# A change to a kernel

A Trainium2 kernel in raw Bass. Each change is traced through the code before it is run; then its result is given, and at the end why.

## The inputs

From the reference program:

~~~python
kernel_name = 'mk_perceiver_d2_seqx_r8_659c73'
~~~

The reference program's inputs, by name, type and shape:

~~~text
x: float32 [128, 32, 128]
ctx_1024: float32 [128, 257, 128]
L0_xattn_qkv_w: float32 [384, 128]
L0_xattn_kv_y_w: float32 [256, 128]
L0_xattn_proj_w: float32 [128, 128]
L0_xattn_proj_b: float32 [128]
L0_xattn_q_norm_w: float32 [8]
L0_xattn_k_norm_w: float32 [8]
L0_attn_Wq: float32 [128, 128]
L0_attn_bq: float32 [128]
L0_attn_Wk: float32 [128, 128]
L0_attn_bk: float32 [128]
L0_attn_Wv: float32 [128, 128]
L0_attn_bv: float32 [128]
L0_attn_Wp: float32 [128, 128]
L0_attn_bp: float32 [128]
L0_attn_lambda_q1: float32 [8, 1, 8]
L0_attn_lambda_k1: float32 [8, 1, 8]
L0_attn_lambda_q2: float32 [8, 1, 8]
L0_attn_lambda_k2: float32 [8, 1, 8]
L0_ffn_gate_w: float32 [64, 128]
L0_ffn_w_gate: float32 [64, 96, 128]
L0_ffn_w_up: float32 [64, 96, 128]
L0_ffn_w_down: float32 [64, 128, 96]
L1_xattn_W_qa: float32 [8, 128, 128]
L1_xattn_b_qa: float32 [8, 128]
L1_xattn_W_ka: float32 [8, 128, 128]
L1_xattn_b_ka: float32 [8, 128]
L1_xattn_W_va: float32 [8, 128, 128]
L1_xattn_b_va: float32 [8, 128]
L1_xattn_W_qt: float32 [8, 128, 128]
L1_xattn_b_qt: float32 [8, 128]
L1_xattn_W_kt: float32 [8, 128, 128]
L1_xattn_b_kt: float32 [8, 128]
L1_xattn_W_vt: float32 [8, 128, 128]
L1_xattn_b_vt: float32 [8, 128]
L1_xattn_W_o: float32 [8, 128, 128]
L1_xattn_b_o: float32 [8, 128]
L1_xattn_W_ffn: float32 [8, 128, 128]
L1_xattn_b_ffn: float32 [8, 128]
L1_xattn_gamma: float32 [8, 128]
L1_xattn_beta: float32 [8, 128]
L1_xattn_gating_factor: float32 [8]
L1_attn_Wq: float32 [128, 128]
L1_attn_bq: float32 [128]
L1_attn_Wk: float32 [128, 128]
L1_attn_bk: float32 [128]
L1_attn_Wv: float32 [128, 128]
L1_attn_bv: float32 [128]
L1_attn_Wo: float32 [128, 128]
L1_attn_bo: float32 [128]
L1_ffn_ln1_g: float32 [128]
L1_ffn_ln1_b: float32 [128]
L1_ffn_w_qkv: float32 [128, 384]
L1_ffn_b_qkv: float32 [384]
L1_ffn_w_o: float32 [128, 128]
L1_ffn_b_o: float32 [128]
L1_ffn_ln2_g: float32 [128]
L1_ffn_ln2_b: float32 [128]
L1_ffn_gate_w: float32 [128, 8]
L1_ffn_gate_b: float32 [8]
L1_ffn_W1: float32 [8, 128, 512]
L1_ffn_b1: float32 [8, 512]
L1_ffn_W2: float32 [8, 512, 128]
L1_ffn_b2: float32 [8, 128]
~~~

## The kernel

This version passes the check below. Parts that the changes do not touch are left out, as marked.

~~~python
import concourse.bass as bass
from concourse import mybir
from contextlib import ExitStack
from concourse.alu_op_type import AluOpType as ALU
FP32 = mybir.dt.float32
FP32R = mybir.dt.float32r
ACT = mybir.ActivationFunctionType
AX = mybir.AxisListType
P = 128
B, N, D = 128, 32, 128
M = 257
BT = P // N
TILES = B // BT
# ... lines 14 to 29 left out
    at = 0
# ... lines 31 to 39 left out
    def __init__(self, sem, per=1, first=0):
        self.sem, self.per, self.first = sem, per, first
    def upto(self, tile, n=None):
        return tile * self.per + (self.per if n is None else n) + self.first
    def given(self, tile, n=None):
        value = self.upto(tile, n)
        return not isinstance(value, int) or value > 0
def bc(ap, shape):
    return ap.broadcast_to(list(shape))
def copy(pool, out, in_, one):
    for _ in in_.shape[2:]:
        one = one.unsqueeze(1)
# ... lines 52 to 70 left out
    act.activation(dst, log, ACT.Exp, scale=-0.5).then_inc(done.sem, 1)
def moments(dve, S, buf, slots, i, src, n="", after=None, each=True):
    stats, mean, rstd = buf
    mine = slice(slots[0][0], slots[-1][0] + 1)
# ... lines 75 to 79 left out
            dve.wait_ge(S["done"].sem, S["done"].upto(t - len(slots)))
# ... lines 81 to 84 left out
        ins = dve.bn_aggr(mean[:, s, :], stats[:, s, :])
    ins.then_inc(S["mean" + n].sem, 1)
def normalize(dve, S, buf, slots, i, src, dst, n=""):
# ... lines 88 to 94 left out
    ident, own4, quad = sh["ident"], sh["own4"], sh["quad"]
    H, HD = 16, 8
    G = H * N // P
    HG = H // G
    PAIR = SLOTS // 2
    STEPS = TILES // PAIR
    GW = HG * (HD + 1)
    def w(k):
        return W[:, SQUARES.index(cfg[k]), :]
# ... lines 104 to 108 left out
    S = signals(nc, prefix, "stats mean log rstd normed stats2 mean2 log2 rstd2 normed2 xT_turned xT qk_made q k "
                "kbd q_zeroed v_made vbd scored maxed shifted p inv p_turned pT mixed scaled biased o "
                "o_turned oT projected with_bias done:1:4")
# ... lines 112 to 118 left out
        def sb(name, *shape):
            return ctx.enter_context(nc.sbuf_tensor(f"{prefix}_{name}", [P, SLOTS, *shape], FP32))
# ... lines 121 to 123 left out
        xn, xT = sb("xn", D), sb("xT", D)
# ... lines 125 to 127 left out
        mx, inv = sb("mx", H), sb("inv", H)
        sub, prob = sb("sub", H, N), sb("prob", H, N)
        pT = sb("pT", G, P)
        o1, o2, oT, y1 = sb("o1", D), sb("o2", D), sb("oT", D), sb("y1", D)
# ... lines 132 to 181 left out
                        pe.wait_ge(S["oT"].sem, S["oT"].upto(t))
                    pe.transpose(ps[:, s, 0, 0:P], r.normed[:, t, :], ident).then_inc(R["turned"].sem, 1)
# ... lines 184 to 186 left out
                    pe.wait_ge(R["xT"].sem, R["xT"].upto(t))
# ... lines 188 to 191 left out
                pe.wait_ge(R["masked"].sem, R["masked"].upto(j))
# ... lines 193 to 202 left out
            def turn_x(slots):
                for s, t in slots:
                    pe.wait_ge(S["normed"].sem, S["normed"].upto(t))
                    pe.transpose(ps[:, s, 0, 0:P], xn[:, s, :], ident).then_inc(S["xT_turned"].sem, 1)
            def queries_and_keys(slots):
                for s, t in slots:
                    pe.wait_ge(S["xT"].sem, S["xT"].upto(t))
                    if S["with_bias"].given(t - SLOTS):
                        pe.wait_ge(S["with_bias"].sem, S["with_bias"].upto(t - SLOTS))
# ... lines 212 to 229 left out
                    mm.then_inc(S["scored"].sem, 1)
# ... lines 231 to 239 left out
                    pe.wait_ge(S["pT"].sem, S["pT"].upto(t))
# ... lines 241 to 246 left out
                    mm.then_inc(S["mixed"].sem, 1)
# ... lines 248 to 251 left out
            def project(slots):
                for s, t in slots:
                    pe.wait_ge(S["oT"].sem, S["oT"].upto(t))
                    pe.matmul(ps[:, s, 1, 3 * P:4 * P], oT[:, s, :], w("o"), start=True, stop=True)\
                        .then_inc(S["projected"].sem, 1)
# ... lines 257 to 312 left out
                        act.activation(xT[:, s, :], ps[:, s, 0, 0:P], ACT.Copy).then_inc(S["xT"].sem, 1)
# ... lines 314 to 320 left out
                    act.wait_ge(R["turned"].sem, R["turned"].upto(t))
                    if r.scale is None:
                        act.activation(r_xT[:, s, :], ps[:, s, 0, 0:P], ACT.Copy).then_inc(R["xT"].sem, 1)
                    else:
                        act.activation(r_xT[:, s, :], ps[:, s, 0, 0:P], ACT.Identity, bias=r.bias, scale=r.scale)\
                            .then_inc(R["xT"].sem, 1)
# ... lines 327 to 329 left out
                act.activation(exped[:, mine, :], shifted[:, mine, :], ACT.Exp).then_inc(R["exped"].sem, 1)
# ... lines 331 to 337 left out
                            act.wait_ge(S["scored"].sem, S["scored"].upto(t - SLOTS))
# ... lines 339 to 349 left out
            def exp(slots):
                for s, t in slots:
                    act.wait_ge(S["shifted"].sem, S["shifted"].upto(t))
                    act.activation(prob[:, s, :, :], sub[:, s, :, :], ACT.Exp, scale=float(HD) ** -0.5)\
                        .then_inc(S["p"].sem, 1)
            def keep_pT(slots):
                for s, t in slots:
                    act.wait_ge(S["p_turned"].sem, S["p_turned"].upto(t))
                    act.activation(pT[:, s, :, :], ps[:, s, 1, :].rearrange("p (g n) -> p g n", g=G), ACT.Copy)\
                        .then_inc(S["pT"].sem, 1)
            def keep_oT(slots):
                for s, t in slots:
                    act.wait_ge(S["o_turned"].sem, S["o_turned"].upto(t))
                    act.activation(oT[:, s, :], ps[:, s, 0, 2 * P:3 * P], ACT.Copy).then_inc(S["oT"].sem, 1)
# ... lines 364 to 407 left out
                    pool.wait_ge(S["with_bias"].sem, S["with_bias"].upto(t))
                    res = sh["acc"] if twice else x
                    pool.tensor_tensor(res[:, bass.ds(t, 1), :], res[:, bass.ds(t, 1), :], y1[:, s:s + 1, :],
                                       ALU.add).then_inc(S["done"].sem, 1)
# ... lines 412 to 438 left out
            dve.sem_inc(S["done"].sem, SLOTS)
# ... lines 440 to 452 left out
            def values(slots):
                for s, t in slots:
                    dve.wait_ge(S["v_made"].sem, S["v_made"].upto(t))
                    v = ps[:, s, 0, :].rearrange("p (b h d) -> p b h d", b=BT, h=H)
                    dve.tensor_tensor(vbd[:, s, :, :, 0:HD], v, bc(quad.unsqueeze(1).unsqueeze(3), (P, BT, H, HD)),
                                      ALU.mult).then_inc(S["vbd"].sem, 1)
            def maxima(slots):
                for s, t in slots:
                    dve.wait_ge(S["scored"].sem, S["scored"].upto(t))
                    sc = ps[:, s, 1, :].rearrange("p (h n) -> p h n", h=H)
                    dve.tensor_reduce(mx[:, s, :], sc, AX.X, ALU.max).then_inc(S["maxed"].sem, 1)
            def shift(slots):
                for s, t in slots:
                    dve.wait_ge(S["maxed"].sem, S["maxed"].upto(t))
# ... lines 467 to 471 left out
                    dve.wait_ge(S["mixed"].sem, S["mixed"].upto(t))
                    sums = ps[:, s, 0, 0:H * (HD + 1)].rearrange("p (h d) -> p h d", h=H)[:, :, HD:HD + 1]
                    dve.reciprocal(inv[:, s, :].unsqueeze(2), sums).then_inc(S["inv"].sem, 1)
                for s, t in slots:
                    dve.wait_ge(S["inv"].sem, S["inv"].upto(t))
# ... lines 477 to 491 left out
                    dve.wait_ge(S["projected"].sem, S["projected"].upto(t))
                    dve.wait_ge(S["done"].sem, S["done"].upto(t - SLOTS))
                    dve.tensor_tensor(y1[:, s, :], ps[:, s, 1, 3 * P:4 * P], row("bo"), ALU.add)\
                        .then_inc(S["with_bias"].sem, 1)
# ... lines 496 to 498 left out
                    dve.wait_ge(S["done"].sem, S["done"].upto(t))
# ... lines 500 to 526 left out
                    .then_inc(R["masked"].sem, 1)
# ... lines 528 to 536 left out
                dve.wait_ge(R["masked"].sem, R["masked"].upto(j))
# ... lines 538 to 556 left out
                dve.wait_ge(R["exped"].sem, R["exped"].upto(j))
                dve.tensor_tensor(kept[:, mine, :], mask, exped[:, mine, :], ALU.mult).then_inc(R["kept"].sem, 1)
                dve.tensor_reduce(total[:, mine, :], exped[:, mine, :], AX.X, ALU.add).then_inc(R["total"].sem, 1)
                dve.wait_ge(R["kept"].sem, R["kept"].upto(j))
# ... lines 561 to 568 left out
                dve.reciprocal(rinv[:, mine, :], den[:, mine, :]).then_inc(R["inv"].sem, 1)
                dve.wait_ge(R["inv"].sem, R["inv"].upto(j))
# ... lines 571 to 582 left out
                    dve.wait_ge(S["with_bias"].sem, S["with_bias"].upto(t))
                    dve.tensor_tensor(res[:, t, :], res[:, t, :], y1[:, s, :], ALU.add).then_inc(S["done"].sem, 1)
# ... lines 585 to 647 left out
    exped = sh["lambda_exped"]
# ... lines 649 to 668 left out
    ident, quad, pick, batch, same8 = sh["ident"], sh["quad"], sh["pick"], sh["batch"], sh["same8"]
    H, HD, G, HG = 16, 8, 4, 4
# ... lines 671 to 673 left out
    UN = 2 * BT
    GW = HG * HD
    def w(k):
        return W[:, SQUARES.index(k), :]
# ... lines 678 to 681 left out
    S = signals(nc, "x", f"k_made:{BT} k_squared:{BT} k_kept:{BT} kss:{BT} k_log:{BT} k_root:{BT} k:{BT} v_made:{BT} v:{BT} "
                f"kx_in:{BT} scored:{BT} maxed:{UN} exped:{UN} kept:{UN} turned:{UN} pT:{UN} mixed:{BT} "
                "stats mean log rstd normed xT_turned xT qk_made qk_squared qk_kept qkss qk_log qk_root qkn own_q "
                "q_wide own_made own_kept vx px_turned pxT mixed_all inv maskinv last_scaled spread spread_last masked halved "
                "summed o_made o_parts oT projected with_bias done")
    ctx_in = [Signal(nc.alloc_semaphore(name=f"x_ctx_in{s}"), 16) for s in range(2)]
    with ExitStack() as ctx:
        def sb(name, *shape):
            return ctx.enter_context(nc.sbuf_tensor(f"x_{name}", [P, *shape], FP32))
# ... lines 691 to 694 left out
        xn, xT = sb("xn", D), sb("xT", D)
# ... lines 696 to 722 left out
        def ahead(t, s, b, n, nxt):
            if b + n < BT:
                return t, s, b + n
            return (t + 1, 1 - s, b + n - BT) if nxt else None
# ... lines 727 to 739 left out
        def ctx_wait(eng, t, s):
            eng.wait_ge(ctx_in[s].sem, (t - s) * 8 + 16)
# ... lines 742 to 820 left out
            def turn_x(t):
                pe.wait_ge(S["normed"].sem, S["normed"].upto(t))
                pe.transpose(ps_x[:, 0:P], xn[:, :], ident).then_inc(S["xT_turned"].sem, 1)
# ... lines 824 to 843 left out
            def project(t):
                pe.wait_ge(S["oT"].sem, S["oT"].upto(t))
                pe.matmul(ps_y[:, 0:D], oT[:, 2, :, :], w("x_o"), start=True, stop=True)\
                    .then_inc(S["projected"].sem, 1)
# ... lines 848 to 946 left out
            def norm_x(t):
                inverse_root(act, S["mean"], S["log"], S["rstd"], t, mean[:, 1:2], logv[:, :], rstd[:, :], 1.0,
                             sh["eps_ln"])
            def keep_xT(t):
                act.wait_ge(S["xT_turned"].sem, S["xT_turned"].upto(t))
                act.activation(xT[:, :], ps_x[:, 0:P], ACT.Copy).then_inc(S["xT"].sem, 1)
# ... lines 953 to 1182 left out
            def invert(t, s):
                dve.wait_ge(S["exped"].sem, S["exped"].upto(t))
                if S["maskinv"].given(t - 1):
                    dve.wait_ge(S["maskinv"].sem, S["maskinv"].upto(t - 1))
                dve.reciprocal(inv[:, :, :], den[:, s, :, :]).then_inc(S["inv"].sem, 1)
# ... lines 1188 to 1258 left out
def cross_attention_two(nc, sh, d):
    x, W, cols, rows = sh["x"], sh["W"], sh["cols"], sh["rows"]
    ident, quad, pick, acc = sh["ident"], sh["quad"], sh["pick"], sh["acc"]
    H, HD, G, HG = 8, 16, 2, 4
    MC = 2
    ML = MC * P
    UN = 2 * BT
    GW = HG * HD
    def w(k):
        return W[:, SQUARES.index(k), :]
# ... lines 1269 to 1277 stand in the diff
    ctx_in = [Signal(nc.alloc_semaphore(name=f"y_ctx_in{s}"), 16) for s in range(2)]
    with ExitStack() as ctx:
        def sb(name, *shape, p=P, dt=FP32):
            return ctx.enter_context(nc.sbuf_tensor(f"y_{name}", [p, *shape], dt))
# ... lines 1282 to 1284 left out
        SPLIT = SQUARES.index("y_ka")
# ... lines 1286 to 1289 left out
        gate, mask = sb("gate", 4), sb("mask", HG)
        ka, kt, ka_sin, kt_sin = sb("ka", 2, M), sb("kt", 2, M), sb("ka_sin", M), sb("kt_sin", M)
# ... lines 1292 to 1295 left out
        wide = sb("wide", 2, 2, BT, HG, N)
        KB = 2 * BT
        last, vlb, vl = sb("last", 2, KB), sb("vlb", D, p=KB), sb("vl", 2, BT, D, p=KB)
        of_kind, of_batch, bias_l = sb("of_kind", 2, p=KB), sb("of_batch", BT, p=KB), sb("bias_l", D, p=KB)
        mx, den = sb("mx", 2), sb("den", 2, BT, G)
# ... lines 1301 to 1307 stand in the diff
        ps_t = ctx.enter_context(nc.psum_tensor("y_ps_t", [P, WIDE], FP32))
        ps_o = ctx.enter_context(nc.psum_tensor("y_ps_o", [P, BT, D], FP32))
# ... lines 1310 to 1315 stand in the diff
            tile(1, 1)
# ... lines 1317 to 1335 left out
        def w_parts(first, last=None):
            at, to = SQUARES.index(first) - SPLIT, SQUARES.index(last or first) - SPLIT + 1
# ... lines 1338 to 1340 left out
        def ctx_wait(eng, t, s):
            eng.wait_ge(ctx_in[s].sem, (t - s) * 8 + 16)
        @block.tensor
        def _(pe):
            def scores(t, s, u):
# ... lines 1346 to 1353 left out
                for k in range(2):
                    mine = slice(k * GW, (k + 1) * GW)
# ... lines 1356 to 1358 left out
            def turn(t, s, u):
                p = u % 2
                pe.wait_ge(S["exped"].sem, S["exped"].upto(t, u + 1))
                if u == 0:
                    if S["plT"].given(t - 1):
                        pe.wait_ge(S["plT"].sem, S["plT"].upto(t - 1))
                else:
                    pe.wait_ge(S["pT"].sem, S["pT"].upto(t, u))
                for g in range(2):
                    for c in range(MC):
# ... lines 1369 to 1387 stand in the diff
                pe.wait_ge(S["pT"].sem, S["pT"].upto(t))
                for p in range(G):
                    mm = pe.transpose(ps_t[0:KB, p * P:(p + 1) * P], pl[:, s, p, :, :], ident)
                mm.then_inc(S["pl_turned"].sem, 1)
# ... lines 1392 to 1401 stand in the diff
                products(pe, ps_x[:, 0:EVEN], w_parts("y_ka"), ctx_parts(s, j))
                products(pe, ps_y[:, 0:EVEN], w_parts("y_kas"), ctx_parts(s, j))\
                    .then_inc(S["ka_made"].sem, 1)
            def keys_t(t, s, j):
                pe.wait_ge(S["ka_parts"].sem, S["ka_parts"].upto(t, j + 1))
                products(pe, ps_x[:, 0:EVEN], w_parts("y_kt"), ctx_parts(s, j))
                products(pe, ps_y[:, 0:EVEN], w_parts("y_kts"), ctx_parts(s, j))\
                    .then_inc(S["kt_made"].sem, 1)
            def values(t, s, j):
# ... lines 1411 to 1415 left out
            def turn_x(t):
                pe.wait_ge(S["normed"].sem, S["normed"].upto(t))
                pe.transpose(ps_y[:, 0:P], xn[:, :], ident).then_inc(S["xT_turned"].sem, 1)
            def own_q(t):
                pe.wait_ge(S["xT"].sem, S["xT"].upto(t))
                for k, name in enumerate(("y_qa", "y_qt", "y_qas", "y_qts")):
                    mm = pe.matmul(ps_y[:, k * P:(k + 1) * P], w(name), xT[:, :], start=True, stop=True)
                mm.then_inc(S["q_made"].sem, 1)
            def last_values(t, s):
                pe.wait_ge(S["last_kept"].sem, S["last_kept"].upto(t))
                pe.matmul(ps_y[0:KB, P:2 * P], last[:, 0, :], w("y_va"), start=True, stop=False)
# ... lines 1427 to 1439 stand in the diff
                own_q(0)
                ctx_wait(pe, 0, 0)
                pe.wait_ge(S["q_parts"].sem, S["q_parts"].upto(0))
                last_values(0, 0)
                pe.wait_ge(S["vl_biased"].sem, S["vl_biased"].upto(0))
                keys_a(0, 0, 0)
                keys_t(0, 0, 0)
# ... lines 1447 to 1533 stand in the diff
        def _(act):
            def exp(t, s, u):
                b, p = divmod(u, 2)
                act.wait_ge(S["maxed"].sem, S["maxed"].upto(t, u + 1))
                if S["turned"].given(t, u - 1):
                    act.wait_ge(S["turned"].sem, S["turned"].upto(t, u - 1))
                if S["kept"].given(t, u - 1):
                    act.wait_ge(S["kept"].sem, S["kept"].upto(t, u - 1))
                if u == 0:
                    if S["inv"].given(t - 2):
                        act.wait_ge(S["inv"].sem, S["inv"].upto(t - 2))
                ins = act.activation(prob[:, p, :, :], ps_s[:, 2 * p:2 * p + 2, 0:M], ACT.Exp, bias=mx[:, p:p + 1],
                                     accum_out=den[:, s, b, p:p + 1])
# ... lines 1547 to 1554 stand in the diff
                inverse_root(act, S["mean"], S["log"], S["rstd"], t, mean[:, 1:2], logv[:, :], rstd[:, :], 1.0,
                             sh["eps_ln"])
            def keep_xT(t):
                act.wait_ge(S["xT_turned"].sem, S["xT_turned"].upto(t))
                act.activation(xT[:, :], ps_y[:, 0:P], ACT.Copy).then_inc(S["xT"].sem, 1)
            def keep_last(t):
# ... lines 1561 to 1569 stand in the diff
                    if S["v_made"].given(t - 2):
                        act.wait_ge(S["v_made"].sem, S["v_made"].upto(t - 2))
                act.activation(ctx_hi[:, s, b, 0:M], ctxT[:, s, b, :], ACT.Copy).then_inc(S["ctx_rounded"].sem, 1)
            def start():
                for b in range(BT):
                    round_ctx(0, 0, b)
                act.wait_ge(S["gate_in"].sem, S["gate_in"].upto(0, 16))
# ... lines 1577 to 1608 stand in the diff
            return eng.tensor_tensor(wide[:, s, k, :, :, :], bc(some.unsqueeze(2), (P, BT, HG, N)),
                                     bc(mask[:, :].unsqueeze(1).unsqueeze(3), (P, BT, HG, N)), ALU.mult)
        @block.gpsimd
        def _(pool):
            def add_keys(name, dst, part, t, j):
                pool.wait_ge(S[name + "_parts"].sem, S[name + "_parts"].upto(t, j + 1))
                pool.tensor_tensor(dst[:, j % 2, :], dst[:, j % 2, :], part[:, :], ALU.add).then_inc(S[name].sem, 1)
            def keep(t, s, u):
                b, p = divmod(u, 2)
                pool.wait_ge(S["exped"].sem, S["exped"].upto(t, u + 1))
                if u == 0:
                    if S["pl_turned"].given(t - 2):
                        pool.wait_ge(S["pl_turned"].sem, S["pl_turned"].upto(t - 2))
# ... lines 1622 to 1641 stand in the diff
                    pool.wait_ge(S["last_made"].sem, S["last_made"].upto(t - 1))
                copy(pool, last[:, 0, 0:BT].unsqueeze(2), ctxT[:, s, :, ML:M], sh["one"])
                copy(pool, last[:, 1, BT:KB].unsqueeze(2), ctxT[:, s, :, ML:M], sh["one"])\
                    .then_inc(S["last_kept"].sem, 1)
            def split_ctx(t, s, b):
# ... lines 1647 to 1653 left out
            def pick_row(t, k):
# ... lines 1655 to 1666 left out
            def start():
# ... lines 1668 to 1673 left out
                for part in (ctx_hi, ctx_lo):
                    for s in range(2):
                        copy(pool, part[:, s, :, M:EVEN], sh["batch"].unsqueeze(2), sh["one"])
                for b in range(BT):
                    split_ctx(0, 0, b)
                pool.wait_ge(S["last_zeroed"].sem, S["last_zeroed"].upto(0))
# ... lines 1680 to 1716 stand in the diff
                tile(t, t % 2, prev=t > 0, nxt=t + 1 < TILES)
            add(TILES - 1)
        @block.vector
        def _(dve):
            def maximum(t, s, u):
# ... lines 1722 to 1727 left out
            def rotate(name, k, dst, part, t, j):
                dve.wait_ge(S[name + "_made"].sem, S[name + "_made"].upto(t, j + 1))
                if S["scored"].given(t, 2 * j - 2):
                    dve.wait_ge(S["scored"].sem, S["scored"].upto(t, 2 * j - 2))
                if S[name].given(t, j):
                    dve.wait_ge(S[name].sem, S[name].upto(t, j))
                dve.scalar_tensor_tensor(dst[:, j % 2, :], ps_x[:, 0:M], col("y_b" + name), cos, ALU.add, ALU.mult)
                dve.scalar_tensor_tensor(part[:, :], ps_y[:, 0:M], col("y_b" + name + "s"), sin, ALU.add, ALU.mult)\
# ... lines 1736 to 1743 stand in the diff
            def weigh(t, s):
# ... lines 1745 to 1750 left out
            def sum_rows(t):
# ... lines 1752 to 1756 left out
            def add_rows(t):
                dve.wait_ge(S["summed"].sem, S["summed"].upto(t))
                dve.tensor_tensor(x[:, bass.ds(t, 1), :], x[:, bass.ds(t, 1), :], summed[:, :].unsqueeze(1), ALU.add)\
                    .then_inc(S["gathered"].sem, 1)
            def moments(t):
# ... lines 1762 to 1768 left out
            def norm_x(t):
# ... lines 1770 to 1774 left out
            def rotate_own(t):
# ... lines 1776 to 1780 left out
                for k, name in enumerate(("y_bqa", "y_bqt")):
                    for dst, table, at, more in ((q, cos, k, ""), (q_sin, sin, 2 + k, "s")):
                        part = ps_y[:, at * P:(at + 1) * P].rearrange("p (b n) -> p b n", b=BT)
                        ins = dve.scalar_tensor_tensor(dst[:, k, :].rearrange("p (b n) -> p b n", b=BT), part,
# ... lines 1785 to 1787 left out
            def widen_a(t, s):
                dve.wait_ge(S["qa"].sem, S["qa"].upto(t))
                widen(dve, s, 0).then_inc(S["wide_a"].sem, 1)
            def keep_last_values(t, s):
                dve.wait_ge(S["last_made"].sem, S["last_made"].upto(t))
                if S["vl"].given(t - 1):
# ... lines 1794 to 1814 stand in the diff
                    dve.wait_ge(S["done"].sem, S["done"].upto(t - 1))
                dve.tensor_tensor(y[:, :], ps_y[:, 0:P], rows[:, ROWS.index("y_bo"), :], ALU.add)\
                    .then_inc(S["with_bias"].sem, 1)
            def start():
# ... lines 1819 to 1851 left out
                keep_values(0, 0, 0)
                weigh(1, 1)
                sum_rows(1)
# ... lines 1855 to 1896 stand in the diff
# ... lines 1897 to 1904 left out
def feed_forward(nc, sh):
# ... lines 1906 to 1908 left out
    with ExitStack() as ctx:
        def sb(name, *shape):
            return ctx.enter_context(nc.sbuf_tensor(f"z_{name}", [P, MANY, *shape], FP32))
        stats, mean, rstd, logv = sb("stats", 6), sb("mean", 2), sb("rstd", 1), sb("logv", 1)
        xn, xT, y1, y2 = sb("xn", D), sb("xT", D), sb("y1", D), sb("y2", D)
        ps = ctx.enter_context(nc.psum_tensor("z_ps", [P, MANY, WIDE], FP32))
# ... lines 1915 to 1927 left out
        def _(act):
            with act.Fori(0, TILES // MANY) as i:
# ... lines 1930 to 1932 left out
                for s, t in slots:
                    act.wait_ge(S["turned"].sem, S["turned"].upto(t))
                    act.activation(xT[:, s, :], ps[:, s, 0:P], ACT.Identity, bias=cols[:, b:b + 1],
                                   scale=cols[:, g:g + 1]).then_inc(S["xT"].sem, 1)
# ... lines 1937 to 1963 left out
LOWEST = -3e38
REGION = B * N + P
# ... lines 1966 to 1970 left out
LONG = D + 4
class Routing:
    def __init__(self, nc, ctx, sh, d, prefix, E, TOP, BLOCKS, LATE, xs, normed, gate_w, gate_b, share=None, idy=None, scale=None, bias=None):
        def sb(name, *shape, dt=FP32, p=P):
            return ctx.enter_context(nc.sbuf_tensor(f"{prefix}_{name}", [p, *shape], dt))
# ... lines 1976 to 2029 left out
        def sb(name, *shape, dt=FP32, p=P):
            return ctx.enter_context(nc.sbuf_tensor(f"{prefix}_{name}", [p, *shape], dt))
# ... lines 2032 to 2129 left out
        def sb(name, *shape, dt=FP32, p=P):
            return ctx.enter_context(nc.sbuf_tensor(f"f_{name}", [p, *shape], dt))
# ... lines 2132 to 2279 left out
    def sb(name, *shape):
        return ctx.enter_context(nc.sbuf_tensor(f"g_{name}", [P, *shape], FP32))
# ... lines 2282 to 2294 left out
        def sb(name, *shape, dt=FP32, p=P):
            return ctx.enter_context(nc.sbuf_tensor(f"g_{name}", [p, *shape], dt))
# ... lines 2297 to 2478 left out
        def sb(name, shape):
            return ctx.enter_context(nc.sbuf_tensor(name, shape, FP32))
# ... lines 2481 to 2631 left out
~~~

## The check

Each version is built for the chip and then run in the instruction-level simulator with its race detector on. The run must end, and the outputs must be finite and agree with the reference within bounds. A version can fail by a data race, a semaphore race, a deadlock, NaN or inf, wrong values, a read of memory that it has not written, or a refusal by the build. The simulator fills memory that was never written with NaN and refuses most reads of bytes that still belong to an earlier tile.

## Change 1, to the kernel above

~~~diff
--- before.py
+++ after.py
@@ -1269,9 +1269,9 @@
     def col(k):
         return cols[:, COLS.index(k):COLS.index(k) + 1]
     S = signals(nc, "y", f"ka_made:{BT} kt_made:{BT} ka_parts:{BT} kt_parts:{BT} ka:{BT} kt:{BT} v_made:{BT} v:{BT} "
-                f"scored:{UN} maxed:{UN} exped:{UN} kept:{UN} turned:{UN} pT:{UN} mixed:{UN} "
+                f"scored:{UN} maxed:{UN} exped:{UN} kept:{UN} turned:{UN} pT:{UN} mixed:{BT} "
                 "stats mean log rstd normed z_kept xT_turned xT q_made q_parts qa qt wide_a wide_t last_made "
-                "vl_biased vl pl_turned plT mixed_all inv maskinv masked o_made oT projected with_bias done "
+                "vl_biased vl pl_turned plT mixed_all inv maskinv spread o_made masked halved oT projected with_bias done "
                 "last_zeroed last_kept row_masks:3 w_rounded ctx_rounded:4 ctx_split:4 rope_in gate_in gate_exped gate:4 "
                 "weighed summed gathered")
     rows_in = [Signal(nc.alloc_semaphore(name=f"y_rows_in{s}"), 16 * TOP1) for s in range(2)]
@@ -1301,7 +1301,8 @@
         prob = sb("prob", 2, 2, M)
         pl = sb("pl", 2, G, 2, BT)
         pT, plT = sb("pT", 2, 2, MC, P), sb("plT", G, P, p=KB)
-        inv, maskinv, om, oT, y = sb("inv", BT, G), sb("maskinv", BT, G, HG), sb("om", BT, H, HD), sb("oT", P), sb("y", D)
+        inv, maskinv, om, oT, y = sb("inv", BT, G), sb("maskinv", BT, G, HG), sb("om", BT, H, HD), sb("oT", BT, N), sb("y", D)
+        own, half = sb("own", BT, HG, N), sb("half", BT, 2, N)
         picked, weighed, summed = sb("picked", 2, TOP1 * D), sb("weighed", TOP1, D), sb("summed", D)
         idy, w8, ys = sh["idy"], sh["w8"], d["ys"]
         ps_s = ctx.enter_context(nc.psum_tensor("y_ps_s", [P, 4, WIDE], FP32))
@@ -1310,6 +1311,11 @@
         ps_x = ctx.enter_context(nc.psum_tensor("y_ps_x", [P, WIDE], FP32))
         ps_y = ctx.enter_context(nc.psum_tensor("y_ps_y", [P, WIDE], FP32))
         block = ctx.enter_context(nc.Block())
+        SPARE = M + 3
+        def ahead(t, s, b, nxt):
+            if b + 1 < BT:
+                return t, s, b + 1
+            return (t + 1, 1 - s, 0) if nxt else None
         def run(eng, tile, start, finish):
             start()
             tile(0, 0, prev=False)
@@ -1369,19 +1375,19 @@
                         mm = pe.transpose(ps_t[:, (g * MC + c) * P:(g * MC + c + 1) * P],
                                           prob[:, p, g, c * P:(c + 1) * P], ident)
                 mm.then_inc(S["turned"].sem, 1)
-            def mix(t, s, u):
-                b, p = divmod(u, 2)
-                pe.wait_ge(S["pT"].sem, S["pT"].upto(t, u + 1))
+            def mix(t, s, b):
+                pe.wait_ge(S["pT"].sem, S["pT"].upto(t, 2 * b + 2))
                 pe.wait_ge(S["v"].sem, S["v"].upto(t, b + 1))
-                if u == 0:
+                if b == 0:
                     if S["masked"].given(t - 1):
                         pe.wait_ge(S["masked"].sem, S["masked"].upto(t - 1))
                 for g in range(2):
-                    at = p * GW
                     for c in range(MC):
-                        mm = pe.matmul(ps_o[:, b, at:at + GW], pT[:, u % 2, g, c, :],
-                                       v[:, b % 2, c, g * D + at:g * D + at + GW],
-                                       start=(u == 0 and g == 0 and c == 0), stop=False, skip_group_check=True)
+                        for p in range(G):
+                            mine = slice(p * GW, (p + 1) * GW)
+                            mm = pe.matmul(ps_o[mine, b, :], v[:, b % 2, c, g * D + p * GW:g * D + (p + 1) * GW],
+                                           pT[:, p, g, c, :], start=(b == 0 and g == 0 and c == 0), stop=False,
+                                           skip_group_check=True)
                 mm.then_inc(S["mixed"].sem, 1)
             def turn_last(t, s):
                 pe.wait_ge(S["kept"].sem, S["kept"].upto(t))
@@ -1392,10 +1398,11 @@
             def mix_last(t, s):
                 pe.wait_ge(S["vl"].sem, S["vl"].upto(t))
                 pe.wait_ge(S["plT"].sem, S["plT"].upto(t))
-                for p in range(G):
-                    at = slice(p * GW, (p + 1) * GW)
-                    mm = pe.matmul(ps_o[:, :, at], plT[:, p, :], vl[:, s, :, at], start=False, stop=True,
-                                   skip_group_check=True)
+                for b in range(BT):
+                    for p in range(G):
+                        mine = slice(p * GW, (p + 1) * GW)
+                        mm = pe.matmul(ps_o[mine, b, :], vl[:, s, b, mine], plT[:, p, :], start=False, stop=True,
+                                       skip_group_check=True)
                 mm.then_inc(S["mixed_all"].sem, 1)
             def keys_a(t, s, j):
                 pe.wait_ge(S["ctx_split"].sem, S["ctx_split"].upto(t, j + 1))
@@ -1427,13 +1434,15 @@
                 pe.matmul(ps_y[0:KB, P:2 * P], last[:, 1, :], w("y_vt"), start=False, stop=True)\
                     .then_inc(S["last_made"].sem, 1)
             def gather(t):
-                pe.wait_ge(S["masked"].sem, S["masked"].upto(t))
+                pe.wait_ge(S["spread"].sem, S["spread"].upto(t))
+                if S["masked"].given(t - 1):
+                    pe.wait_ge(S["masked"].sem, S["masked"].upto(t - 1))
                 for b in range(BT):
-                    mm = pe.matmul(ps_y[:, b * N:(b + 1) * N], om[:, b, :, :], pick, start=True, stop=True)
+                    mm = pe.matmul(ps_s[:, b, SPARE:SPARE + P], om[:, b, :, :], ident, start=True, stop=True)
                 mm.then_inc(S["o_made"].sem, 1)
             def project(t):
                 pe.wait_ge(S["oT"].sem, S["oT"].upto(t))
-                pe.matmul(ps_y[:, 0:P], oT[:, :], w("y_o"), start=True, stop=True)\
+                pe.matmul(ps_y[:, 0:P], oT[:, :, :], w("y_o"), start=True, stop=True)\
                     .then_inc(S["projected"].sem, 1)
             def start():
                 turn_x(0)
@@ -1447,87 +1456,54 @@
                 values(0, 0, 0)
             def tile(t, s, prev=True, nxt=True):
                 n = 1 - s
-                scores(t, s, 0)
-                scores(t, s, 1)
-                pe.wait_ge(S["v"].sem, S["v"].upto(t, 1))
-                if prev:
-                    if S["with_bias"].given(t - 2):
-                        pe.wait_ge(S["with_bias"].sem, S["with_bias"].upto(t - 2))
-                keys_a(t, s, 1)
-                if prev:
-                    mix(t - 1, n, UN - 2)
-                    turn(t - 1, n, UN - 1)
-                keys_t(t, s, 1)
-                if prev:
-                    mix(t - 1, n, UN - 1)
-                    turn_last(t - 1, n)
-                values(t, s, 1)
-                if nxt:
-                    turn_x(t + 1)
-                scores(t, s, 2)
-                scores(t, s, 3)
-                turn(t, s, 0)
-                pe.wait_ge(S["v"].sem, S["v"].upto(t, 2))
-                if nxt:
-                    pe.wait_ge(S["xT"].sem, S["xT"].upto(t + 1))
-                keys_a(t, s, 2)
-                if prev:
-                    mix_last(t - 1, n)
-                turn(t, s, 1)
-                keys_t(t, s, 2)
-                mix(t, s, 0)
-                mix(t, s, 1)
-                values(t, s, 2)
-                if prev:
-                    gather(t - 1)
-                turn(t, s, 2)
-                if nxt:
-                    if not isinstance(t, int) or t > 0:
-                        pe.wait_ge(S["oT"].sem, S["oT"].upto(t - 1))
-                    ctx_wait(pe, t + 1, n)
-                    last_values(t + 1, n)
-                scores(t, s, 4)
-                scores(t, s, 5)
-                pe.wait_ge(S["v"].sem, S["v"].upto(t, 3))
-                if prev:
-                    pe.wait_ge(S["oT"].sem, S["oT"].upto(t - 1))
-                if nxt:
-                    pe.wait_ge(S["vl_biased"].sem, S["vl_biased"].upto(t + 1))
-                keys_a(t, s, 3)
-                mix(t, s, 2)
-                turn(t, s, 3)
-                keys_t(t, s, 3)
-                mix(t, s, 3)
-                pe.wait_ge(S["kt_parts"].sem, S["kt_parts"].upto(t, 4))
-                if nxt:
-                    own_q(t + 1)
-                values(t, s, 3)
-                turn(t, s, 4)
-                scores(t, s, 6)
-                scores(t, s, 7)
-                pe.wait_ge(S["v"].sem, S["v"].upto(t, 4))
-                if nxt:
-                    pe.wait_ge(S["q_parts"].sem, S["q_parts"].upto(t + 1))
-                    keys_a(t + 1, n, 0)
-                mix(t, s, 4)
-                turn(t, s, 5)
-                if nxt:
-                    keys_t(t + 1, n, 0)
-                mix(t, s, 5)
-                if nxt:
-                    values(t + 1, n, 0)
-                turn(t, s, 6)
-                if prev:
-                    project(t - 1)
+                for b in range(BT):
+                    one = ahead(t, s, b, nxt)
+                    if one:
+                        pe.wait_ge(S["v"].sem, S["v"].upto(t, b + 1))
+                        if b == 0 and S["with_bias"].given(t - 2):
+                            pe.wait_ge(S["with_bias"].sem, S["with_bias"].upto(t - 2))
+                        if b == 2 and nxt:
+                            pe.wait_ge(S["xT"].sem, S["xT"].upto(t + 1))
+                            pe.wait_ge(S["vl_biased"].sem, S["vl_biased"].upto(t + 1))
+                        if b == 3:
+                            pe.wait_ge(S["q_parts"].sem, S["q_parts"].upto(t + 1))
+                        keys_a(*one)
+                    scores(t, s, 2 * b)
+                    scores(t, s, 2 * b + 1)
+                    if b:
+                        turn(t, s, 2 * b - 1)
+                    elif prev:
+                        turn(t - 1, n, UN - 1)
+                    if one:
+                        keys_t(*one)
+                    if b:
+                        mix(t, s, b - 1)
+                    elif prev:
+                        mix(t - 1, n, BT - 1)
+                        turn_last(t - 1, n)
+                    if b == 2 and nxt:
+                        pe.wait_ge(S["kt_parts"].sem, S["kt_parts"].upto(t, 4))
+                        own_q(t + 1)
+                    if one:
+                        values(*one)
+                    if b == 0 and prev:
+                        gather(t - 1)
+                        mix_last(t - 1, n)
+                    if b == 1 and nxt:
+                        turn_x(t + 1)
+                        ctx_wait(pe, t + 1, n)
+                        last_values(t + 1, n)
+                    if b == 3 and prev:
+                        project(t - 1)
+                    turn(t, s, 2 * b)
             def finish():
                 t, s = TILES - 1, 1
-                mix(t, s, UN - 2)
                 turn(t, s, UN - 1)
-                mix(t, s, UN - 1)
+                mix(t, s, BT - 1)
                 turn_last(t, s)
+                gather(t)
                 mix_last(t, s)
                 pe.wait_ge(S["with_bias"].sem, S["with_bias"].upto(t - 1))
-                gather(t)
                 project(t)
             run(pe, tile, start, finish)
         @block.scalar
@@ -1547,8 +1523,8 @@
                 ins.then_inc(S["exped"].sem, 1)
             def keep_pT(t, s, u):
                 act.wait_ge(S["turned"].sem, S["turned"].upto(t, u + 1))
-                if S["mixed"].given(t, u - 1):
-                    act.wait_ge(S["mixed"].sem, S["mixed"].upto(t, u - 1))
+                if S["mixed"].given(t, u // 2):
+                    act.wait_ge(S["mixed"].sem, S["mixed"].upto(t, u // 2))
                 act.activation(pT[:, u % 2, :, :, :], ps_t[:, :].rearrange("p (g c n) -> p g c n", g=2, c=MC),
                                ACT.Copy).then_inc(S["pT"].sem, 1)
             def norm_x(t):
@@ -1561,9 +1537,28 @@
                 act.wait_ge(S["pl_turned"].sem, S["pl_turned"].upto(t))
                 act.activation(plT[:, :, :], ps_t[0:KB, 0:G * P].rearrange("p (g n) -> p g n", g=G), ACT.Copy)\
                     .then_inc(S["plT"].sem, 1)
-            def keep_oT(t):
-                act.wait_ge(S["o_made"].sem, S["o_made"].upto(t))
-                act.activation(oT[:, :], ps_y[:, 0:P], ACT.Copy).then_inc(S["oT"].sem, 1)
+            def spread(t):
+                act.wait_ge(S["maskinv"].sem, S["maskinv"].upto(t))
+                if S["o_made"].given(t - 1):
+                    act.wait_ge(S["o_made"].sem, S["o_made"].upto(t - 1))
+                act.activation(om[:, :, :, :].rearrange("p b h d -> p (b h) d"),
+                               bc(maskinv[:, :, :, :].rearrange("p b g h -> p (b g h)").unsqueeze(2), (P, BT * H, HD)),
+                               ACT.Copy).then_inc(S["spread"].sem, 1)
+            def widen_t(t, s):
+                act.wait_ge(S["qa"].sem, S["qa"].upto(t))
+                if isinstance(t, int) and t == 0:
+                    act.wait_ge(S["gate"].sem, S["gate"].upto(0))
+                for h in range(HG):
+                    ins = act.activation(wide[:, s, 1, :, h, :], q[:, 1, :].rearrange("p (b n) -> p b n", b=BT), ACT.Copy,
+                                         scale=mask[:, h:h + 1])
+                ins.then_inc(S["wide_t"].sem, 1)
+            def spread_last_values(t, s):
+                act.wait_ge(S["vl_biased"].sem, S["vl_biased"].upto(t))
+                if S["mixed_all"].given(t - 2):
+                    act.wait_ge(S["mixed_all"].sem, S["mixed_all"].upto(t - 2))
+                for b in range(BT):
+                    ins = act.activation(vl[:, s, b, :], vlb[:, :], ACT.Copy, scale=of_batch[:, b:b + 1])
+                ins.then_inc(S["vl"].sem, 1)
             def round_ctx(t, s, b):
                 if b == 0:
                     ctx_wait(act, t, s)
@@ -1577,32 +1572,37 @@
                 act.activation(gate[:, 1:2], gate[:, 0:1], ACT.Exp, scale=-1.0).then_inc(S["gate_exped"].sem, 1)
                 norm_x(0)
                 keep_xT(0)
+                widen_t(0, 0)
+                spread_last_values(0, 0)
             def tile(t, s, prev=True, nxt=True):
                 n = 1 - s
-                exp(t, s, 0)
-                if prev:
-                    keep_pT(t - 1, n, UN - 1)
-                if nxt:
-                    norm_x(t + 1)
-                exp(t, s, 1)
-                if prev:
-                    keep_last(t - 1)
-                if nxt:
-                    keep_xT(t + 1)
-                    round_ctx(t + 1, n, 0)
-                keep_pT(t, s, 0)
-                for u in range(2, UN):
-                    exp(t, s, u)
-                    if nxt and u < 2 + BT - 1:
-                        round_ctx(t + 1, n, u - 1)
-                    if u == 3 and prev:
-                        keep_oT(t - 1)
-                    keep_pT(t, s, u - 1)
+                for b in range(BT):
+                    if b == 0 and prev:
+                        spread(t - 1)
+                    if b == 2 and nxt:
+                        keep_xT(t + 1)
+                    if b:
+                        keep_pT(t, s, 2 * b - 1)
+                    elif prev:
+                        keep_pT(t - 1, n, UN - 1)
+                    exp(t, s, 2 * b)
+                    exp(t, s, 2 * b + 1)
+                    if b == 0 and prev:
+                        keep_last(t - 1)
+                    if b == 0 and nxt:
+                        norm_x(t + 1)
+                    if b == 2 and nxt:
+                        spread_last_values(t + 1, n)
+                    if b == 3 and nxt:
+                        widen_t(t + 1, n)
+                    if nxt:
+                        round_ctx(t + 1, n, b)
+                    keep_pT(t, s, 2 * b)
             def finish():
                 t = TILES - 1
+                spread(t)
                 keep_pT(t, 1, UN - 1)
                 keep_last(t)
-                keep_oT(t)
             run(act, tile, start, finish)
         def widen(eng, s, k):
             some = q[:, k, :].rearrange("p (b n) -> p b n", b=BT)
@@ -1622,20 +1622,7 @@
                 copy(pool, pl[:, s, p, :, b:b + 1], prob[:, p, :, ML:M], sh["one"]).then_inc(S["kept"].sem, 1)
             def add_queries(t, s):
                 pool.wait_ge(S["q_parts"].sem, S["q_parts"].upto(t))
-                if S["wide_a"].given(t - 1):
-                    pool.wait_ge(S["wide_a"].sem, S["wide_a"].upto(t - 1))
                 pool.tensor_tensor(q[:, :, :], q[:, :, :], q_sin[:, :, :], ALU.add).then_inc(S["qa"].sem, 1)
-                pool.wait_ge(S["qa"].sem, S["qa"].upto(t))
-                if isinstance(t, int) and t == 0:
-                    pool.wait_ge(S["gate"].sem, S["gate"].upto(0))
-                widen(pool, s, 1).then_inc(S["wide_t"].sem, 1)
-            def spread_last_values(t, s):
-                pool.wait_ge(S["vl_biased"].sem, S["vl_biased"].upto(t))
-                if S["mixed_all"].given(t - 2):
-                    pool.wait_ge(S["mixed_all"].sem, S["mixed_all"].upto(t - 2))
-                pool.tensor_tensor(vl[:, s, :, :], bc(vlb[:, :].unsqueeze(1), (KB, BT, D)),
-                                   bc(of_batch[:, :].unsqueeze(2), (KB, BT, D)), ALU.mult)\
-                    .then_inc(S["vl"].sem, 1)
             def keep_last_keys(t, s):
                 ctx_wait(pool, t, s)
                 if S["last_made"].given(t - 1):
@@ -1680,37 +1667,33 @@
                 keep_last_keys(0, 0)
                 keep_z(0)
                 add_queries(0, 0)
-                spread_last_values(0, 0)
                 add_keys("ka", ka, ka_sin, 0, 0)
                 add_keys("kt", kt, kt_sin, 0, 0)
                 for k in range(TOP1):
                     pick_row(2, k)
             def tile(t, s, prev=True, nxt=True):
                 n = 1 - s
-                for u in range(UN):
-                    j, odd = divmod(u, 2)
-                    if j < 3 and odd:
-                        add_keys("kt", kt, kt_sin, t, j + 1)
-                    elif j < 3:
-                        add_keys("ka", ka, ka_sin, t, j + 1)
-                    elif nxt and not odd:
-                        add_keys("ka", ka, ka_sin, t + 1, 0)
-                    elif nxt:
-                        add_keys("kt", kt, kt_sin, t + 1, 0)
-                    keep(t, s, u)
-                    if u == 1 and nxt:
+                for b in range(BT):
+                    one = ahead(t, s, b, nxt)
+                    if one:
+                        add_keys("ka", ka, ka_sin, one[0], one[2])
+                    if t + 3 < TILES:
+                        pick_row(t + 3, 2 * b)
+                    keep(t, s, 2 * b)
+                    if one:
+                        add_keys("kt", kt, kt_sin, one[0], one[2])
+                    keep(t, s, 2 * b + 1)
+                    if b == 0 and nxt:
+                        keep_last_keys(t + 1, n)
+                    if b == 1 and nxt:
                         keep_z(t + 1)
+                    if b == 2 and nxt:
+                        add_queries(t + 1, n)
                     if t + 3 < TILES:
-                        pick_row(t + 3, u)
-                    if 2 <= u < BT + 2 and nxt:
-                        split_ctx(t + 1, n, u - 2)
-                    if u == 1 and nxt:
-                        keep_last_keys(t + 1, n)
-                    if u == 3 and nxt:
-                        spread_last_values(t + 1, n)
-                    if u == 5 and nxt:
-                        add_queries(t + 1, n)
-                    if u == 7 and prev:
+                        pick_row(t + 3, 2 * b + 1)
+                    if nxt:
+                        split_ctx(t + 1, n, b)
+                    if b == 3 and prev:
                         add(t - 1)
             start()
             for t in range(TILES):
@@ -1736,8 +1719,8 @@
                     .then_inc(S[name + "_parts"].sem, 1)
             def keep_values(t, s, j):
                 dve.wait_ge(S["v_made"].sem, S["v_made"].upto(t, j + 1))
-                if S["mixed"].given(t, 2 * j - 2):
-                    dve.wait_ge(S["mixed"].sem, S["mixed"].upto(t, 2 * j - 2))
+                if S["mixed"].given(t, j - 1):
+                    dve.wait_ge(S["mixed"].sem, S["mixed"].upto(t, j - 1))
                 bias = rows[:, ROWS.index("y_bva"):ROWS.index("y_bvt") + 1, :].rearrange("p a d -> p (a d)")
                 dve.tensor_tensor(v[:, j % 2, :, :], ps_x[:, :].rearrange("p (c d) -> p c d", c=MC),
                                   bc(bias.unsqueeze(1), (P, MC, 2 * D)), ALU.add).then_inc(S["v"].sem, 1)
@@ -1794,21 +1777,28 @@
                     dve.wait_ge(S["vl"].sem, S["vl"].upto(t - 1))
                 dve.tensor_tensor(vlb[:, :], ps_y[0:KB, P:2 * P], bias_l[:, :], ALU.add)\
                     .then_inc(S["vl_biased"].sem, 1)
-            def output(t, s):
+            def invert(t, s):
                 dve.wait_ge(S["exped"].sem, S["exped"].upto(t))
                 dve.reciprocal(inv[:, :, :], den[:, s, :, :]).then_inc(S["inv"].sem, 1)
                 dve.wait_ge(S["inv"].sem, S["inv"].upto(t))
+                if S["spread"].given(t - 1):
+                    dve.wait_ge(S["spread"].sem, S["spread"].upto(t - 1))
                 dve.tensor_tensor(maskinv[:, :, :, :], bc(inv[:, :, :].unsqueeze(3), (P, BT, G, HG)),
                                   bc(quad[:, 0:HG].unsqueeze(1).unsqueeze(1), (P, BT, G, HG)), ALU.mult)\
                     .then_inc(S["maskinv"].sem, 1)
-                dve.wait_ge(S["maskinv"].sem, S["maskinv"].upto(t))
+            def own_heads(t):
                 dve.wait_ge(S["mixed_all"].sem, S["mixed_all"].upto(t))
-                if S["o_made"].given(t - 1):
-                    dve.wait_ge(S["o_made"].sem, S["o_made"].upto(t - 1))
-                dve.tensor_tensor(om[:, :, :, :].rearrange("p b h d -> p (b h) d"),
-                                  ps_o[:, :, :].rearrange("p b (k d) -> p (b k) d", d=HD),
-                                  bc(maskinv[:, :, :, :].rearrange("p b g h -> p (b g h)").unsqueeze(2),
-                                     (P, BT * H, HD)), ALU.mult).then_inc(S["masked"].sem, 1)
+                dve.wait_ge(S["o_made"].sem, S["o_made"].upto(t))
+                dve.tensor_tensor(own[:, :, :, :].rearrange("p b h n -> p b (h n)"), ps_o[:, :, :],
+                                  ps_s[:, :, SPARE:SPARE + P], ALU.mult).then_inc(S["masked"].sem, 1)
+            def sum_heads(t):
+                dve.wait_ge(S["masked"].sem, S["masked"].upto(t))
+                dve.tensor_tensor(half[:, :, :, :], own[:, :, 0:2, :], own[:, :, 2:4, :], ALU.add)\
+                    .then_inc(S["halved"].sem, 1)
+                dve.wait_ge(S["halved"].sem, S["halved"].upto(t))
+                if S["projected"].given(t - 1):
+                    dve.wait_ge(S["projected"].sem, S["projected"].upto(t - 1))
+                dve.tensor_tensor(oT[:, :, :], half[:, :, 0, :], half[:, :, 1, :], ALU.add).then_inc(S["oT"].sem, 1)
             def with_bias(t):
                 dve.wait_ge(S["projected"].sem, S["projected"].upto(t))
                 if S["done"].given(t - 1):
@@ -1855,42 +1845,44 @@
                 add_rows(1)
             def tile(t, s, prev=True, nxt=True, more=True):
                 n = 1 - s
-                for u in range(UN):
-                    j, odd = divmod(u, 2)
-                    where = (t, j + 1) if j < 3 else (t + 1, 0)
-                    if u == 1 and nxt:
+                for b in range(BT):
+                    one = ahead(t, s, b, nxt)
+                    if b == 0 and prev:
+                        invert(t - 1, n)
+                    if b == 2 and nxt:
+                        keep_last_values(t + 1, n)
+                    if one:
+                        rotate("ka", 0, ka, ka_sin, one[0], one[2])
+                    maximum(t, s, 2 * b)
+                    maximum(t, s, 2 * b + 1)
+                    if one:
+                        rotate("kt", 1, kt, kt_sin, one[0], one[2])
+                    if b == 0 and nxt:
+                        moments(t + 1)
+                    if b == 1 and prev:
+                        sum_heads(t - 1)
+                    if b == 2 and more and nxt:
+                        add_rows(t + 2)
+                    if one:
+                        keep_values(one[0], s, one[2])
+                    if b == 0 and nxt:
                         norm_x(t + 1)
-                    if odd and (j < 3 or nxt):
-                        rotate("kt", 1, kt, kt_sin, *where)
-                    maximum(t, s, u)
-                    if u == 5 and nxt:
+                    if b == 0 and prev:
+                        own_heads(t - 1)
+                    if b == 1 and more and nxt:
+                        weigh(t + 2, s)
+                        sum_rows(t + 2)
+                    if b == 2 and nxt:
                         rotate_own(t + 1)
-                    if j < 3 or nxt:
-                        if odd:
-                            keep_values(where[0], s, where[1])
-                        else:
-                            rotate("ka", 0, ka, ka_sin, *where)
-                    if u == 0 and nxt:
-                        moments(t + 1)
-                    if u == 2 and prev:
-                        output(t - 1, n)
-                    if u == 3 and nxt:
-                        if not isinstance(t, int) or t > 0:
-                            dve.wait_ge(S["oT"].sem, S["oT"].upto(t - 1))
-                        keep_last_values(t + 1, n)
-                    if u == 4 and more and nxt:
-                        weigh(t + 2, s)
-                    if u == 5 and more and nxt:
-                        sum_rows(t + 2)
-                    if u == 6 and nxt:
+                    if b == 3 and nxt:
                         widen_a(t + 1, n)
-                    if u == 6 and more and nxt:
-                        add_rows(t + 2)
-                    if u == 7 and prev:
+                    if b == 3 and prev:
                         with_bias(t - 1)
             def finish():
                 t = TILES - 1
-                output(t, 1)
+                invert(t, 1)
+                own_heads(t)
+                sum_heads(t)
                 with_bias(t)
             start()
             tile(0, 0, prev=False)
~~~

### Trace

1. Hunks in order.
- Signals: `mixed` goes from UN to BT per tile; `spread` and `halved` are new.
- Buffers: `oT` is reshaped to (BT, N); `own` and `half` are new.
- `SPARE = M + 3` = 260, and `ahead` is new.
- PE `mix`/`mix_last`: the output in `ps_o` is transposed, in partition halves.
- PE `gather`: now writes `ps_s[:, b, 260:388]` instead of `ps_y`.
- PE `project` and the PE tile order are rewritten.
- ACT: `keep_pT` waits on `mixed` by pairs. `keep_oT` is removed. `spread`, `widen_t` and `spread_last_values` are added.
- Pool: `widen` and `spread_last_values` are removed, and the order is new.
- DVE: `keep_values` waits `upto(t, j - 1)`. `output` is split into `invert`, `own_heads` and `sum_heads`, and the order is new.

2. Shapes of `mix`. `ps_o[mine, b, :]` with `mine` 0:64 or 64:128 is [64, 128]. The stationary `v[...]` is [128, 64] and the moving `pT[:, p, g, c, :]` is [128, 128]. Output starts 0 and 64 are column-tile positions. `ps_o` is 4·128·4 = 2048 bytes, one bank. `start` is true at b=0, g=0, c=0 for each p, so quadrants 0-1 and then 2-3 are cleared. At b=1 the bits of columns 128:256 are clear, so the first product overwrites and the later ones add. `mix_last` adds with [8, 64] against [8, 128]. The accumulation is sound.

3. Is the algebra preserved? `spread` fills `om[q, b, head, d]` with `maskinv`. `gather` against `ident` transposes it to [(head d), q]. `own_heads` multiplies by `ps_o`, also [(head d), b, q]. Summing over h of q=(h n) gives `oT` [(head d), b, n]. This equals the old `om` times `pick`.

4. Counts. `keep_pT(t, u)` waits for `mixed` at 4t + u//2. For u=0 that is mix(t-1, 3), which PE issues at b=0 ahead of turn(t, 0). For u=3 it is 4t+1, mix(t, 0), issued at b=1. For u=7 it is 4t+3, mix(t, 2), issued at b=3. `keep_values` at j=2 waits for 4t+1, which frees v slot 0; for j=0 it is 4t-1, mix(t-1, 2), which frees slot 0 as well. All are met.

5. Is there a cycle at b=0? PE: keys_a(t,1), scores 0 and 1, turn(t-1,7), keys_t, mix(t-1,3), turn_last, values, gather, mix_last, turn(t,0). ACT: spread(t-1) needs maskinv(t-1), which DVE issues first in the tile from exped(t-1). keep_pT(t-1,7) needs the turn above. exp 0 and 1 follow the maxima, then keep_last gives plT for mix_last. DVE reaches own_heads only after both maxima and keep_values. No cycle appears. At b=2 PE waits on xT(t+1) and vl_biased(t+1). Both come from work PE issued at b=1 and from the first DVE and ACT items of b=2. At b=3 `q_parts` follows own_q from b=2. In `finish`, spread precedes gather. This closes for the printed waits.

6. Moved operands on ACT. `widen_t` reads `q` after `qa` and `mask` after `gate` (per 4, so 4 at tile 0). `spread_last_values` now reads `of_batch` on ACT. Its writer is in unprinted lines. The chain vl_biased, last_made, last_kept does pass through Pool's start code, but the order of the writer cannot be shown from the print. `add_queries` drops its wait on wide_a; the head of `rotate_own` is unprinted.

7. Who else uses the banks of `ps_s` when `gather` writes? `ps_s` is [P, 4, WIDE]; one slot per bank fits its indexing, since columns reach 388 and scores use 0:257. Bytes do not overlap. Yet gather(t-1) writes all four slots at b=0 of tile t, just after scores(t,0) and scores(t,1) filled slots 0-1 and 2-3. ACT then runs `exp(t, s, 0)` reading `ps_s[:, 0:2, 0:M]` and exp(t,s,1) reading slots 2-3.

8. Does anything order gather(t-1) after those two exps? It waits `spread` at t-1, which ACT issues ahead of exp(t,0), and `masked` at t-2. Earlier PE waits cover exped(t-1), pT(t-1), kept(t-1) and v(t,1). `values` has unprinted waits, presumably on DVE's parts, and DVE never waits for exp(t, 0) before rotate kt at b=0. The first PE wait for exped(t,1) is in turn(t,s,0), after gather. So a PE write and an ACT read of one bank and quadrant are unordered. The Trainium skill's PSUM page says this pair collides even at disjoint columns, and the rule is to guard by bank.

9. The reverse side. `own_heads(t - 1)` reads `ps_s[:, :, 260:388]` on DVE at the end of b=0. PE's scores(t,2) at b=1 writes slots 0-1. Before it PE waits on v(t,2), which is keep_values(t,1), issued by DVE ahead of own_heads. On PE, `masked` is waited only by mix(t,0), later in b=1, and by the next gather. The head of `scores` is unprinted, but this diff does not touch it and it had no earlier reason to wait for masked on `ps_s`. A second unordered pair is likely here, and exp(t,·) against own_heads is an ACT-DVE pair on one bank.

10. `ps_y` at b=1: `turn_x(t + 1)` writes 0:P, then `last_values` writes P:2P, waiting only on ctx and last_kept. ACT's `keep_xT` reads 0:P at b=2. The old tile waited `xT` before keys_a(2) and waited `oT` before last_values, though its columns were disjoint from what ACT read. Those waits went with the removed block. DVE's keep_last_values can also read that bank beside keep_xT; the old DVE wait on oT is gone too.

11. Operand legality. `own_heads` gives `tensor_tensor` two PSUM inputs, `ps_o` and `ps_s`. The Trainium skill's PSUM page says a VectorE instruction may take at most one tensor input from PSUM, and a second is read as zeros with no error. On the chip `own` would be zero. The skill does not say that the build refuses it, so a refusal is possible but not shown.

12. Remaining buffers. `own`, `half` and `oT` are rewritten after their readers: DVE waits for `halved` in sum_heads(t-1) before own_heads(t), and for `masked` at t before sum_heads(t) rewrites `half`, and `projected` at t-1 guards oT. `maskinv` is guarded by spread(t-1), and `om` by o_made(t-1).

13. Weighing. Counts, shapes and liveness hold. Steps 8 to 10 leave same-bank accesses by different engines unordered, in every middle tile. Step 11 adds an illegal pair of PSUM inputs, which ends as a refusal or as wrong values if it is enforced. Nothing printed shows that the build enforces it, while the bank conflicts rest on printed waits. The forecast is a data race, with gather against exp met first.

Verdict before the run: it fails with a data race (chance of passing: 20 in 100).

### Result

The version was refused by the build.

~~~text
AssertionError: tensor_tensor: in0 and in1 cannot both be in PSUM; an instruction reads at most one non-scalar input from PSUM (copy one to SBUF first)
  line 1702, in cross_attention_two: @block.vector
  line 1889, in _: tile(1, 1)
  line 1871, in tile: own_heads(t - 1)
  line 1792, in own_heads: dve.tensor_tensor(own[:, :, :, :].rearrange("p b h n -> p b (h n)"), ps_o[:, :, :],
~~~

## Trying a fix

Step 11 of the trace found this fault. The refusal at line 1792, reached from `own_heads(t - 1)` in `tile(1, 1)`, names in0 and in1 of `tensor_tensor`: `ps_o` and `ps_s`. Copying the latter into `own`, then multiplying in place, needs no new buffer; `masked:2` orders the pair.

~~~diff
--- before.py
+++ after.py
@@ -1272,5 +1272,5 @@
                 f"scored:{UN} maxed:{UN} exped:{UN} kept:{UN} turned:{UN} pT:{UN} mixed:{BT} "
                 "stats mean log rstd normed z_kept xT_turned xT q_made q_parts qa qt wide_a wide_t last_made "
-                "vl_biased vl pl_turned plT mixed_all inv maskinv spread o_made masked halved oT projected with_bias done "
+                "vl_biased vl pl_turned plT mixed_all inv maskinv spread o_made masked:2 halved oT projected with_bias done "
                 "last_zeroed last_kept row_masks:3 w_rounded ctx_rounded:4 ctx_split:4 rope_in gate_in gate_exped gate:4 "
                 "weighed summed gathered")
@@ -1788,8 +1788,10 @@
                     .then_inc(S["maskinv"].sem, 1)
             def own_heads(t):
+                dve.wait_ge(S["o_made"].sem, S["o_made"].upto(t))
+                heads = own[:, :, :, :].rearrange("p b h n -> p b (h n)")
+                dve.tensor_copy(heads, ps_s[:, :, SPARE:SPARE + P]).then_inc(S["masked"].sem, 1)
+                dve.wait_ge(S["masked"].sem, S["masked"].upto(t, 1))
                 dve.wait_ge(S["mixed_all"].sem, S["mixed_all"].upto(t))
-                dve.wait_ge(S["o_made"].sem, S["o_made"].upto(t))
-                dve.tensor_tensor(own[:, :, :, :].rearrange("p b h n -> p b (h n)"), ps_o[:, :, :],
-                                  ps_s[:, :, SPARE:SPARE + P], ALU.mult).then_inc(S["masked"].sem, 1)
+                dve.tensor_tensor(heads, ps_o[:, :, :], heads, ALU.mult).then_inc(S["masked"].sem, 1)
             def sum_heads(t):
                 dve.wait_ge(S["masked"].sem, S["masked"].upto(t))
~~~

Each vector instruction now has one PSUM input. The two increments per tile match `masked:2`, so `mix`, `gather` and `sum_heads` still wait for the product, and `upto(t, 1)` orders the copy before it. `halved` already frees `own`. No buffer or semaphore is added. The main risk is the bank sharing of steps 8 to 10, which the refusal hid; if the race detector works by bank, it shows next. Chance of passing: 54 in 100.

The patched version failed with a data race.

~~~text
PsumBankConflict: PSUM bank conflict (core 0): DVE READ(y_ps_y) and the earlier Activation READ(y_ps_y) both use PSUM bank 7, partitions 0-31, and nothing orders them: the earlier instruction is Activation instruction #2238 and engine DVE is only synchronized with Activation instructions through #2233. Two engines may not access one 2048-byte PSUM bank within the same 32-partition quadrant at the same time, reads included and whether or not their bytes overlap (here partitions 0-127 on Activation and 0-7 on DVE): the bank is one single-ported RAM per partition and the hardware does not arbitrate. On trn2 the NEFF runs to completion and NRT reports TRAINIUM_NC_ERROR_TYPE_PSUM_COLLISION (NRT_EXEC_COMPLETED_WITH_ERR, code 1004), a colliding read can return corrupted data and a colliding Activation or DVE write is mostly dropped; measured for every pairing of a PE write, an Activation read or write and a DVE read or write in one block, clean across quadrants and across banks. Order the two with a semaphore wait, or put them on different banks. (neuron-cc's scheduler fences such pairs, in
~~~

### A second try, on top of the first

The refusal is gone; the bank sharing of steps 8 to 10, hidden by it, now shows. Both reads use `ps_y` in bank 7: Activation #2238 has partitions 0-127, as in `keep_xT`; DVE has 0-7, as in `keep_last_values`. DVE is synchronized only through #2233. `last_values` follows `turn_x` without waiting for `xT`, so `last_made` cannot order them. The message is cut off after its fence remark. To order them through `last_made`, PE must wait for `xT` before `last_values`, but ACT's `keep_pT(t, s, 2)` precedes `keep_xT` and needs the later `turn(t, s, 2)`; `keep_xT` must therefore move ahead of it. The same slip on `ps_s` needs `exped` at 8t + 2 before `gather(t - 1)`, and the copy's `masked`, 2(t - 1) + 1, before `scores(t, s, 2)`.

~~~diff
--- before.py
+++ after.py
@@ -1469,4 +1469,6 @@
                             pe.wait_ge(S["q_parts"].sem, S["q_parts"].upto(t + 1))
                         keys_a(*one)
+                    if b == 1 and prev:
+                        pe.wait_ge(S["masked"].sem, S["masked"].upto(t - 1, 1))
                     scores(t, s, 2 * b)
                     scores(t, s, 2 * b + 1)
@@ -1488,8 +1490,10 @@
                         values(*one)
                     if b == 0 and prev:
+                        pe.wait_ge(S["exped"].sem, S["exped"].upto(t, 2))
                         gather(t - 1)
                         mix_last(t - 1, n)
                     if b == 1 and nxt:
                         turn_x(t + 1)
+                        pe.wait_ge(S["xT"].sem, S["xT"].upto(t + 1))
                         ctx_wait(pe, t + 1, n)
                         last_values(t + 1, n)
@@ -1580,6 +1584,4 @@
                     if b == 0 and prev:
                         spread(t - 1)
-                    if b == 2 and nxt:
-                        keep_xT(t + 1)
                     if b:
                         keep_pT(t, s, 2 * b - 1)
@@ -1592,4 +1594,6 @@
                     if b == 0 and nxt:
                         norm_x(t + 1)
+                    if b == 1 and nxt:
+                        keep_xT(t + 1)
                     if b == 2 and nxt:
                         spread_last_values(t + 1, n)
~~~

The chain `xT`, `last_values`, `last_made` now orders the two reads of bank 7, and the `ps_s` banks pass from `exp` to `gather`, to the copy, to the next scores. The added waits close no printed cycle: `exp` 0 and 1 need only `turn(t - 1, n, UN - 1)`, the copy needs only b = 0 work, and `turn_x` needs nothing behind the moved `keep_xT`. Left-out waits in `values`, `scores` and `rotate_own` remain the main risk. Chance of passing: 72 in 100.

The patched version passed the check.

The run confirms the whole patch in the simulator; it was not run on a chip. The patch cures both faults. No run tested the two `ps_s` waits alone. The first lines of `values` and `scores` are left out, so the print does not settle that both waits were needed. Unless waits there already ordered the pairs, the two give up overlap of `gather` with `exp` 0 and 1, and of the copy with `scores(t, s, 2)`. "must therefore move" is too strong: `last_values` behind `turn(t, s, 2)` would also do. "need only `turn(t - 1, n, UN - 1)`" is false: `exp` also waits for `maxed` and `kept`.

## Why change 1 failed

The first rule is the limit of one PSUM tensor input per VectorE instruction, which the PSUM page of the Trainium skill states and the build enforces. The old `output` kept to it: `ps_o` was multiplied by `maskinv`, which is in SBUF.

The second rule guards PSUM by bank and quadrant, reads included. In the old middle tiles PE waited for `xT` before `keys_a(t, s, 2)`, well ahead of `last_values`, and the old `gather` did not write `ps_s`.

On a chip. The build refuses this version, so no program exists and nothing reaches a chip.

The trace in hindsight. Step 11 quoted the right line and the right rule, then closed it with "a refusal is possible but not shown", and step 13 ranked it below races. The check's own words list a refusal by the build, and the build precedes every run. The operands' `psum_tensor` allocations were printed, so the violation is certain on every schedule.

The failing version never ran, but the first try's run bore out step 10: `keep_last_values` can read the bank beside `keep_xT`. The `ps_s` pairs of steps 8 and 9 were reported by no run. The patched version orders them with `exped` `upto(t, 2)` before `gather(t - 1)` and `masked` `upto(t - 1, 1)` before the `scores` at b=1. It also waits for `xT` at b=1, before `last_values`.

Two smaller claims of the trace were false. Step 9 listed `exp(t,·)` against `own_heads` as a further pair, but the printed waits order it: `own_heads(t - 1)` waits on `mixed_all`, `mix_last` waits on `plT`, and ACT issues `keep_last(t - 1)` after both exps of b=0, while `exp(t, s, 2)` waits for a `maxed` that DVE issues after `own_heads`. Step 10 said that the old waits went with the removed block, but change 1 keeps the `xT` wait at b=2, as step 5 says; it only comes too late for `last_values` at b=1.

To carry over. When a change gives a VectorE `tensor_tensor` a new operand, look up the allocation of both inputs. Two from `psum_tensor` make a certain build refusal, which ranks above any race that needs a run.
